# A change to a kernel

A Trainium2 kernel in raw Bass. Each change is traced through the code before it is run; then its result is given, and at the end why.

## The kernel

This version passes the check below. Parts that the changes do not touch are left out, as marked.

~~~python
import concourse.bass as bass
# ... lines 2 to 9 stand in the diff
    B, T, E = out.shape
    TT = T // P
    NT = B * TT
    GP = 16
    C0, C1, C2 = (a.shape[1] // B for a in (x0, x1, x2))
    T1, T2 = idx1.shape[0] // GP, idx2.shape[0] // GP
    EM = w0t.shape[1]
# ... lines 17 to 23 stand in the diff
    TOPK = 2
    NTILE = TOPK * NT + NE - 1
    ROW = E + 2
    ID, GATE = E, E + 1
    EPS = 1e-5
# ... lines 29 to 34 stand in the diff
        def sb(name, shape, dt=fp32):
            return ctx.enter_context(nc.sbuf_tensor(name, shape, dt))
        def ps(name, shape):
            return ctx.enter_context(nc.psum_tensor(name, shape, fp32))
# ... lines 39 to 61 stand in the diff
        lng_b = sb("lng_b", [P, E])
# ... lines 63 to 70 stand in the diff
            def part(shape, dt=fp32):
# ... lines 72 to 77 stand in the diff
                if dt != fp32:
                    a = a.bitcast(dt)
                names = "abcd"[:len(shape) - 1]
                if len(shape) == 2:
                    return a
# ... lines 83 to 98 stand in the diff
        st1 = sb("st1", [P, TT, 6])
        mv1 = sb("mv1", [P, TT, 2])
        rs1 = sb("rs1", [P, TT])
# ... lines 102 to 113 stand in the diff
        onT = sb("onT", [KH, 2 * T])
# ... lines 115 to 132 left out
        iota = sb("iota", [P, NTILE])
# ... lines 134 to 164 left out
        BK = ps("BK", [P, 8, 512])
        S, ST, M0, M1 = BK[:, 0:HU, :], BK[:, HU:2 * HU, :], BK[:, 6, :], BK[:, 7, :]
        H = [BK[:, 2 * p:2 * p + 2, :].rearrange("p b n -> p (b n)")[:, 0:FF] for p in range(2)]
# ... lines 168 to 195 stand in the diff
        def moe_loads(sp):
            sp.wait_ge(s["r_tab"], 1)
            sp.wait_ge(s["sc2"], 16 * NT)
            sp.wait_ge(s["sc1"], 16 * NT)
# ... lines 200 to 288 left out
        def moe_vector(dve):
            done = [0]
# ... lines 291 to 378 left out
        def moe_gpsimd(pool):
# ... lines 380 to 382 left out
            pool.wait_ge(s["pool_r"], B)
# ... lines 384 to 386 left out
            pool.wait_ge(s["r_gate2"], 1)
# ... lines 388 to 394 stand in the diff
                pool.wait_ge(s["m_y"], t + 1)
                pool.wait_ge(s[f"m_meta{p}"], 16 * k + 16)
                wait_prev(pool, s["m_add"], 16 * t)
                nc.gpsimd.tensor_tensor(yg8[p][:, :], ysum[p][:, :], meta[p][:, 1:2].to_broadcast([P, E]),
                                        ALU.mult).then_inc(s["m_yg"], 1)
# ... lines 400 to 410 left out
            with pool.Fori(1, NTILE // 2) as k:
                add(2 * k, k, 0)
                add(2 * k + 1, k, 1)
            add(NTILE - 1, NTILE // 2, 0, more=False)
# ... lines 415 to 430 stand in the diff
                (lnb_b[:, :], ln_b.partition_broadcast(P)),
            ]
# ... lines 433 to 466 stand in the diff
                last.then_inc(s["pe_xT"], 1)
# ... lines 468 to 474 stand in the diff
                    last = nc.tensor.matmul(M0[0:T2, EM:2 * EM], x12T[:, at + c * T2:at + (c + 1) * T2],
# ... lines 476 to 486 stand in the diff
                for c in range(TT):
                    o = M0[:, c * E:(c + 1) * E]
                    nc.tensor.matmul(o, y01[:, c * P:(c + 1) * P], wfa[:, :], start=True, stop=False)
                    last = nc.tensor.matmul(o, y2[:, c * P:(c + 1) * P], wfb[:, :], start=False, stop=True)
                last.then_inc(s["pe_h"], 1)
            def f_x1T(n):
                pe.wait_ge(s["dve_x1"], n + 1)
                for c in range(2):
                    for t in range(TT):
# ... lines 496 to 552 stand in the diff
                    pe.wait_ge(s["dve_v"], i + 1)
                pe.wait_ge(s["act_exp"], U * i + u + 1)
# ... lines 555 to 560 left out
            def b_oT(j, t):
                if t == 0:
                    pe.wait_ge(s["act_oT"], U * j + U)
                else:
                    pe.wait_ge(s["dve_on"], TT * j + t)
                for u in range(U):
                    last = transpose(M1[:, u * HU * 32:(u + 1) * HU * 32], oT[:, u, t * P:(t + 1) * P], HU * 32)
                last.then_inc(s["pe_oT"], 1)
            def b_onT(j):
                pe.wait_ge(s["dve_on"], TT * j + TT)
                for c in range(2):
                    for t in range(TT):
                        f = on[:, t, :, :].rearrange("p h d -> p (h d)")
                        last = transpose(M1[0:KH, (c * TT + t) * P:(c * TT + t + 1) * P],
                                         f[:, c * KH:(c + 1) * KH], P)
                last.then_inc(s["pe_onT"], 1)
            def b_y(j):
# ... lines 578 to 584 left out
            def b_x2T(j):
                pe.wait_ge(s["dve_x2"], j + 1)
                for c in range(2):
                    for t in range(TT):
                        last = transpose(M1[0:KH, (c * TT + t) * P:(c * TT + t + 1) * P],
                                         x2c[:, t, c * KH:(c + 1) * KH], P)
                last.then_inc(s["pe_x2T"], 1)
            def b_lg(j):
                pe.wait_ge(s["act_x2T"], j + 1)
# ... lines 594 to 597 left out
                                                start=(c == 0), stop=(c == 1))
# ... lines 599 to 676 stand in the diff
        def _(act):
            act.wait_ge(s["ld_const"], n_const)
# ... lines 679 to 690 stand in the diff
                wait_prev(act, s["pe_h"], n)
                nc.scalar.activation(y01[:, :], M0[:, 0:T], ACT.Identity, bias=bias01[:, :])
                nc.scalar.activation(y2[0:EM, :], M0[0:EM, T:2 * T], ACT.Identity, bias=bias2[:, :]) \
                    .then_inc(s["act_y"], 1)
            def f_x1T(n):
                act.wait_ge(s["pe_x1T"], n + 1)
# ... lines 697 to 714 stand in the diff
                nc.scalar.activation(pT[u % 2][:, :, :], ST[:, :, :], ACT.Exp).then_inc(s["act_exp"], 1)
            def a_oT(i, u):
                act.wait_ge(s["pe_pv"], U * i + u + 1)
                if u == 0:
                    wait_prev(act, s["pe_oT"], TT * i)
                nc.scalar.activation(oT[:, u, :], M1[0:HU * 32, 0:T], ACT.Copy).then_inc(s["act_oT"], 1)
            def b_onT(j):
                act.wait_ge(s["pe_onT"], j + 1)
                wait_prev(act, s["pe_yat"], j)
                nc.scalar.activation(onT[:, :], M1[0:KH, :], ACT.Copy).then_inc(s["act_onT"], 1)
            def b_x2T(j):
                act.wait_ge(s["pe_x2T"], j + 1)
                wait_prev(act, s["pe_lg"], j)
                nc.scalar.activation(x2T[:, :], M1[0:KH, :], ACT.Copy).then_inc(s["act_x2T"], 1)
            def step(i, p, tok, att, clo):
# ... lines 730 to 774 stand in the diff
                last.then_inc(done_st, 1)
                apart(dve)
# ... lines 777 to 785 left out
            def f_h(n):
                dve.wait_ge(s["pe_h"], n + 1)
                dst = hr[:, ds(TT * n, TT), :]
# ... lines 789 to 791 left out
                dve.wait_ge(s["dve_h"], n + 1)
# ... lines 793 to 795 left out
            def f_x1(n):
                dve.wait_ge(s["pool_rs1"], n + 1)
# ... lines 798 to 808 stand in the diff
                nc.vector.tensor_copy(v[p][:, :, :, 0:HD],
                                      M0[:, 0:TT * E].rearrange("p (t h d) -> p t h d", t=TT, d=HD)) \
# ... lines 811 to 827 stand in the diff
                    wait_prev(dve, s["pe_onT"], j)
                m = M1[:, 0:HEADS * 32].rearrange("p (h d) -> p h d", d=32)
                nc.vector.reciprocal(rden[:, t, :], m[:, :, HD]).then_inc(s["dve_rden"], 1)
                dve.wait_ge(s["dve_rden"], TT * j + t + 1)
# ... lines 832 to 834 left out
            def b_yb(j):
# ... lines 836 to 858 left out
            def b_lg(j):
                dve.wait_ge(s["pe_lg"], j + 1)
                nc.vector.tensor_copy(lg[:, ds(TT * j, TT), :], M1[:, 0:TT * NE].rearrange("p (t e) -> p t e", e=NE)) \
# ... lines 862 to 899 stand in the diff
        def _(pool):
# ... lines 901 to 905 left out
                .then_inc(s["pool_init"], 1)
# ... lines 907 to 915 stand in the diff
                                             bass.IndirectOffsetOnAxis(i1[:, g:g + 1], 0)).then_inc(s["ga1"], 16)
            pool.wait_ge(s["ld_idx0"], 16)
            for c in range(TT):
                for g in range(GP):
# ... lines 920 to 930 stand in the diff
                    .then_inc(s["pool_xs"], 1)
            def rsqrt(rs, mv, var, ready, free, added, done, n):
                pool.wait_ge(ready, n + 1)
                wait_prev(pool, free, n)
# ... lines 935 to 944 stand in the diff
                    rsqrt(rs1, mv1, var1, s["dve_mv1"], s["dve_x1"], s["pool_var1"], s["pool_rs1"], n)
                if clo:
                    hj = hr[:, ds(TT * j, TT), :]
                    pool.wait_ge(s["dve_yn"], j + 1)
                    nc.gpsimd.tensor_tensor(yg[:, :, :], yn[:, :, :], lng_b[:, :].unsqueeze(1).to_broadcast([P, TT, E]),
                                            ALU.mult).then_inc(s["pool_ln"], 1)
                    pool.wait_ge(s["pool_ln"], 2 * j + 1)
                    nc.gpsimd.tensor_tensor(yl[:, :, :], yg[:, :, :], lnb_b[:, :].unsqueeze(1).to_broadcast([P, TT, E]),
                                            ALU.add).then_inc(s["pool_ln"], 1)
# ... lines 954 to 960 stand in the diff
            over_images(pool, step)
# ... lines 962 to 973 left out
def kernel(**inputs):
# ... lines 975 to 980 left out
    B, C, H, _ = x.shape
    T, P = 256, 128
# ... lines 983 to 987 left out
    arrays = {
# ... lines 989 to 995 left out
        "ew1": a["L0_ffn_W1"], "eb1": a["L0_ffn_b1"], "ew2": a["L0_ffn_W2"], "eb2": a["L0_ffn_b2"],
# ... lines 997 to 1003 stand in the diff
    nc = bacc.Bacc("TRN2", target_bir_lowering=False, num_devices=1)
# ... lines 1005 to 1010 left out
~~~

## The check

Each version is built for the chip and then run in the instruction-level simulator with its race detector on. The run must end, and the outputs must be finite and agree with the reference within bounds. A version can fail by a data race, a semaphore race, a deadlock, NaN or inf, wrong values, a read of memory that it has not written, or a refusal by the build. The simulator fills memory that was never written with NaN and refuses most reads of bytes that still belong to an earlier tile. The race detector takes semaphore waits and drains, with what follows from them, as order. Queue order serves between TensorE's matmuls and transposes, except in the row-tile case below; on another engine it does not order a compute instruction's write after an earlier compute instruction's read, whatever the distance. It also counts as data races, when nothing orders them, two engines on one PSUM bank and 32-partition quadrant, reads included; two matmuls from different row tiles of one tiling mode into one bank and quadrant; and two Pool instructions in which different Q7 cores both read or both write the same 16 partitions, the cores being counted from each operand's start partition. A wait on an engine's compute instruction covers its earlier compute instructions. Most reads of SBUF or PSUM bytes last written under another tensor's name are refused, padding included.

## Change 1, to the kernel above

~~~diff
--- before.py
+++ after.py
@@ -2,8 +2,8 @@
 from concourse import mybir
 from contextlib import ExitStack
 def vit_tower(nc, x0, x1, x2, w0t, w1t, w2t, b012, wft, bf, idx0, idx1, idx2, w_qkv, w_out, b_out, ln_g, ln_b,
-              wrt, ew1, eb1, ew2, eb2, c_ident, c_tri, c_interp1, c_interp2, c_kone, c_iota, out):
-    fp32, i32 = mybir.dt.float32, mybir.dt.int32
+              wrt, ew1, eb1, ew2, eb2, c_ident, c_tri, c_interp1, c_interp2, c_iota, out):
+    fp32, bf16, i32 = mybir.dt.float32, mybir.dt.bfloat16, mybir.dt.int32
     ALU, ACT, AX = mybir.AluOpType, mybir.ActivationFunctionType, mybir.AxisListType
     ds = bass.ds
     P = 128
@@ -17,7 +17,11 @@
     KH = E // 2
     HD, HEADS = 16, E // 16
     U, HU = 4, HEADS // 4
-    G = HEADS // 4
+    HH = HEADS // 2
+    NPART = 3
+    QPART, KPART = (0, 0, 1, 1, 0, 2), (0, 1, 0, 1, 2, 0)
+    KS = len(QPART) * HD
+    KM = KS + NPART
     NX1, NX2 = GP * C1 // KH, GP * C2 // KH
     NE, DM, FF = ew1.shape
     FC = FF // P
@@ -29,6 +33,8 @@
     SCALE = 1.0 / HD ** 0.5
     HILO = 512 // P
     xs_d = nc.dram_tensor("slot_rows", (NTILE * P, ROW), fp32).ap()
+    g2_d = nc.dram_tensor("level2_patches", (idx2.shape[0], x2.shape[1]), fp32).ap()
+    qk_d = nc.dram_tensor("qk_parts", (2, 2, NPART, E, T), bf16).ap()
     acc_d = nc.dram_tensor("acc_rows", (NT * P + P, E), fp32).ap()
     ctx = ExitStack()
     with ctx:
@@ -39,23 +45,22 @@
         def sem(name):
             return ctx.enter_context(nc.semaphore(name))
         ident = sb("ident", [P, P])
+        ident16 = sb("ident16", [P, P], bf16)
         tri = sb("tri", [P, P])
         ones = sb("ones", [P, P])
-        kone = sb("kone", [P, 1])
         mhalf = sb("mhalf", [P, TT])
         epsc = sb("epsc", [P, TT])
-        m1c = sb("m1c", [T1, T])
-        m2c = sb("m2c", [T2, T])
-        w0s = sb("w0s", [GP * C0, EM])
+        bd = sb("bd", [P, P])
+        rr = sb("rr", [P, T])
+        bd2 = sb("bd2", [P, EM])
+        rr2 = sb("rr2", [P, T])
         w1s = sb("w1s", [KH, NX1, EM])
         w2s = sb("w2s", [KH, NX2, EM])
         bias01 = sb("bias01", [P, 1])
         bias2 = sb("bias2", [EM, 1])
         wfa = sb("wfa", [P, E])
         wfb = sb("wfb", [EM + 1, E])
-        wq = sb("wq", [KH, 2, G * P])
-        wk = sb("wk", [KH, 2, G * P])
-        wv = sb("wv", [KH, 2, E])
+        wqkv = sb("wqkv", [KH, 2, 3 * E])
         wo = sb("wo", [KH, 2, E])
         wr = sb("wr", [KH, 2, NE])
         bout_b = sb("bout_b", [P, E])
@@ -63,8 +68,11 @@
         lnb_b = sb("lnb_b", [P, E])
         i0 = sb("i0", [P, TT, GP], i32)
         i1 = sb("i1", [T1, GP], i32)
-        i2 = sb("i2", [T2, GP], i32)
-        n_shared = GP * B * (C2 + C1 + TT * C0)
+        i2 = sb("i2", [P, T2 * GP // P], i32)
+        g1 = sb("g1", [T1, GP, B * C1])
+        g0 = sb("g0", [P, TT, GP, B * C0])
+        g2 = sb("g2", [P, T2 * GP // P, B * C2])
+        n_shared = 17000
         shared = sb("shared", [P, n_shared])
         def carve():
             at = [0]
@@ -72,6 +80,8 @@
                 n = 1
                 for d in shape[1:]:
                     n *= d
+                if dt == bf16:
+                    n //= 2
                 a = shared[0:shape[0], at[0]:at[0] + n]
                 at[0] += n
                 assert at[0] <= n_shared
@@ -83,16 +93,10 @@
                 return a.rearrange(f"p ({' '.join(names)}) -> p {' '.join(names)}",
                                    **dict(zip(names[1:], shape[2:])))
             return part
-        early = carve()
-        g2 = early([T2, GP, B * C2])
-        g1 = early([T1, GP, B * C1])
-        g0 = early([P, TT, GP, B * C0])
         xs0 = sb("xs0", [P, TT, GP, C0])
         xs1 = sb("xs1", [T1, GP, C1])
-        xs2 = sb("xs2", [T2, GP, C2])
-        x0T = sb("x0T", [GP * C0, T])
+        xs2 = [sb(f"xs2{p}", [T2, GP, C2]) for p in range(2)]
         x12T = sb("x12T", [KH, NX1 * T1 + NX2 * T2])
-        o12 = sb("o12", [T1, 2 * EM])
         y01 = sb("y01", [P, T])
         y2 = sb("y2", [EM + 1, T])
         hr = sb("hr", [P, NT, E])
@@ -102,12 +106,17 @@
         var1 = sb("var1", [P, TT])
         xn1 = sb("xn1", [P, TT, E])
         x1T = sb("x1T", [KH, 2, T])
-        qT = [sb(f"qT{p}", [P, G, T]) for p in range(2)]
-        kT = [sb(f"kT{p}", [P, G, T]) for p in range(2)]
+        early = carve()
+        qk = early([KH, 2, NPART, 2, T], bf16)
+        qkr = [early([KH, 2 * T]) for which in range(2)]
+        qs = [early([KM, HEADS, T], bf16) for p in range(2)]
+        ks = [early([KM, HEADS, T], bf16) for p in range(2)]
         v = [sb(f"v{p}", [P, TT, HEADS, 2 * HD]) for p in range(2)]
-        negmax = sb("negmax", [P, TT, HEADS, 32])
-        qa = sb("qa", [P, G, T])
-        pT = [sb(f"pT{p}", [P, HU, 2 * T]) for p in range(2)]
+        negmax = sb("negmax", [P, TT, HEADS])
+        nmr = sb("nmr", [P, 2, TT, HH])
+        nm = sb("nm", [P, 2, TT, NPART, HH], bf16)
+        nmT = sb("nmT", [NPART * HH, 2, T], bf16)
+        pT = [early([P, HU, 2 * T]) for p in range(2)]
         oT = sb("oT", [HU * 32, U, T])
         rden = sb("rden", [P, TT, HEADS])
         on = sb("on", [P, TT, HEADS, HD])
@@ -168,28 +177,35 @@
         XT = [BK[:, 4 + p, :] for p in range(2)]
         Y = [BK[:, 6 + p, 0:E] for p in range(2)]
         names = ("ld_const ld_idx0 ld_idx1 ld_idx2 ga0 ga1 ga2 ld_w dve_init pool_init pool_zero ld_pad pool_xs "
-                 "pe_xT pe_o12 pe_y pe_h pe_x1T pe_q01 pe_q2k0 pe_k12 pe_v pe_s pe_nmT pe_st pe_pv "
-                 "pe_oT pe_onT pe_yat pe_x2T pe_lg act_xT act_o12 act_y act_x1T act_q01 act_q2k0 act_exp "
-                 "act_oT act_onT act_x2T dve_max dve_qa dve_on dve_rden dve_h dve_st1 dve_mv1 dve_x1 dve_k12 dve_v "
+                 "pe_xT pe_o12 pe_y pe_h pe_x1T pe_q pe_k pe_v pe_s pe_nmT pe_st pe_pv "
+                 "pe_oT pe_onT pe_yat pe_x2T pe_lg act_xT act_o12 act_y act_x1T act_q act_k act_nmT act_exp "
+                 "act_oT act_onT act_x2T dve_max dve_nmp dve_nm dve_on dve_rden dve_h dve_st1 dve_mv1 dve_x1 dve_q dve_k dve_q3 dve_k3 pool_q pool_k dve_v "
                  "dve_yb dve_st2 dve_mv2 dve_yn dve_st3 dve_mv3 dve_x2 dve_lg pool_rs1 pool_rs2 pool_rs3 "
-                 "pool_var1 pool_var2 pool_var3 pool_ln pool_h2 pool_r st_acc "
+                 "ld_xs20 ld_xs21 st_g2 st_qk0 st_qk1 ld_qk0 ld_qk1 ld_mx0 ld_mx1 pool_var1 pool_var2 pool_var3 pool_ln pool_h2 pool_r st_acc "
                  "r_dve r_ls r_exp r_cnt pe_rank pe_tot r_slot r_gate1 r_gate2 r_tab sc1 sc2 "
                  "m_x0 m_x1 m_wa0 m_wa1 m_wb0 m_wb1 m_b0 m_b1 m_tr m_xT m_s1 m_gelu m_s2 m_y m_yg m_add m_meta0 m_meta1 out_done").split()
         s = {n: sem(n) for n in names}
-        n_const = 20 * 16
+        N_QK = 16 * 2 * len(QPART)
+        n_const = 16 * 16
         block = ctx.enter_context(nc.Block())
         def over_images(eng, step):
             step(-1, 1, True, False, False)
             step(0, 0, True, True, False)
             step(1, 1, True, True, True)
             step(2, 0, True, True, True)
-            with eng.Fori(1, (B - 2) // 2) as k:
+            with eng.Fori(1, B // 2 - 2) as k:
                 step(2 * k + 1, 1, True, True, True)
                 step(2 * k + 2, 0, True, True, True)
+            step(B - 3, (B - 3) % 2, True, True, True)
+            step(B - 2, (B - 2) % 2, True, True, True)
             step(B - 1, (B - 1) % 2, False, True, True)
             step(B, B % 2, False, False, True)
         def apart(eng):
             eng.wait_ge(s["ld_const"], n_const)
+        def more(n):
+            return not isinstance(n, int) or n + 1 < B
+        def half(i, p):
+            return (i - p) // 2
         def wait_prev(eng, which, count):
             if not (isinstance(count, int) and count <= 0):
                 eng.wait_ge(which, count)
@@ -388,7 +404,7 @@
             for t in range(NT):
                 nc.gpsimd.indirect_dma_start(xs_d, bass.IndirectOffsetOnAxis(slot[1][:, t:t + 1], 0),
                                              xrow[:, t, :], None).then_inc(s["sc2"], 16)
-            pool.wait_ge(s["st_acc"], 16 * B)
+            pool.wait_ge(s["st_acc"], 16)
             def load_meta(t, p):
                 pool.dma_start(meta[p][:, :], xs_d[ds(t * P, P), E:ROW]).then_inc(s[f"m_meta{p}"], 16)
             def add(t, k, p, more=True):
@@ -415,16 +431,15 @@
         @block.sync
         def _(sp):
             sp.dma_start(i0[:, :, :], idx0.rearrange("(c p g) -> p c g", c=TT, g=GP)).then_inc(s["ld_idx0"], 16)
-            sp.dma_start(i2[:, :], idx2.rearrange("(p g) -> p g", g=GP)).then_inc(s["ld_idx2"], 16)
+            sp.dma_start(i2[:, :], idx2.rearrange("(p c) -> p c", p=P)).then_inc(s["ld_idx2"], 16)
             sp.dma_start(i1[:, :], idx1.rearrange("(p g) -> p g", g=GP)).then_inc(s["ld_idx1"], 16)
             consts = [
-                (ident[:, :], c_ident), (tri[:, :], c_tri), (kone[:, :], c_kone), (m1c[:, :], c_interp1),
-                (m2c[:, :], c_interp2), (iota[:, :], c_iota), (w0s[:, :], w0t),
+                (ident[:, :], c_ident), (tri[:, :], c_tri), (iota[:, :], c_iota),
                 (w1s[:, :, :], w1t.rearrange("(c p) e -> p c e", p=KH)),
                 (w2s[:, :, :], w2t.rearrange("(c p) e -> p c e", p=KH)),
                 (bias01[:, :], b012[0:P, :]), (bias2[:, :], b012[P:P + EM, :]),
                 (wfa[:, :], wft[0:P, :]), (wfb[0:EM, :], wft[P:E, :]), (wfb[EM:EM + 1, :], bf),
-                (wv[:, :, :], w_qkv[:, 2 * E:3 * E].rearrange("(c p) n -> p c n", p=KH)),
+                (wqkv[:, :, :], w_qkv.rearrange("(c p) n -> p c n", p=KH)),
                 (wo[:, :, :], w_out.rearrange("(c p) n -> p c n", p=KH)),
                 (wr[:, :, :], wrt.rearrange("(c p) n -> p c n", p=KH)),
                 (bout_b[:, :], b_out.partition_broadcast(P)), (lng_b[:, :], ln_g.partition_broadcast(P)),
@@ -433,34 +448,65 @@
             for dst, src in consts:
                 sp.dma_start(dst, src).then_inc(s["ld_const"], 16)
             sp.wait_ge(s["dve_init"], 1)
-            for dst, at in ((wq, 0), (wk, E)):
-                for c in range(2):
-                    sp.dma_start(dst[:, c, :].rearrange("p (h d) -> p h d", d=32)[:, :, 0:HD],
-                                 w_qkv[c * KH:(c + 1) * KH, at:at + E].rearrange("p (h d) -> p h d", d=HD)) \
-                        .then_inc(s["ld_w"], 16)
+            for dst, src in ((bd[0:GP * C0, 0:EM], w0t), (rr[P - T1:P, :], c_interp1), (rr2[0:T2, :], c_interp2)):
+                sp.dma_start(dst, src).then_inc(s["ld_w"], 16)
             sp.wait_ge(s["pool_init"], 3)
             sp.dma_start(xs_d.rearrange("(t p) n -> p t n", p=P),
                          padrow[:, :].unsqueeze(1).to_broadcast([P, NTILE, ROW])).then_inc(s["ld_pad"], 16)
             sp.dma_start(acc_d[NT * P:NT * P + P, :], padrow[:, 0:E]).then_inc(s["ld_pad"], 16)
-            with sp.Fori(0, B) as j:
-                sp.wait_ge(s["pool_r"], j + 1)
-                sp.dma_start(acc_d[ds(j * T, T), :].rearrange("(t p) e -> p t e", p=P),
-                             hr[:, ds(TT * j, TT), :]).then_inc(s["st_acc"], 16)
+            def a_mx(i, p, v):
+                sp.wait_ge(s["act_nmT"], 2 * i + v + 1)
+                for part in range(NPART):
+                    sp.dma_start(qs[p][KS + part:KS + part + 1, v * HH:(v + 1) * HH, :],
+                                 nmT[part * HH:(part + 1) * HH, v, :]).then_inc(s[f"ld_mx{p}"], 16)
+            def f_qk(n, p, m):
+                sp.wait_ge(s["dve_k3"], n + 1)
+                wait_prev(sp, s["pe_st"], U * (n - 1))
+                sp.dma_start(qk_d[p].rearrange("a b (c r) t -> r a b c t", r=KH), qk[:, :, :, :, :]) \
+                    .then_inc(s[f"st_qk{p}"], 16)
+                sp.wait_ge(s[f"st_qk{p}"], 16 * m + 16)
+                for dst, a, parts in ((qs[p], 0, QPART), (ks[p], 1, KPART)):
+                    for r, b in enumerate(parts):
+                        sp.dma_start(dst[r * HD:(r + 1) * HD, :, :],
+                                     qk_d[p, a, b].rearrange("(h d) t -> d h t", d=HD)) \
+                            .then_inc(s[f"ld_qk{p}"], 16)
+            def f_xs2(n, p):
+                wait_prev(sp, s["pe_xT"], n - 1)
+                sp.dma_start(xs2[p][:, :, :], g2_d.rearrange("(t g) (b c) -> b t g c", g=GP, c=C2)[ds(n, 1)]
+                             .rearrange("a t g c -> (a t) g c")).then_inc(s[f"ld_xs2{p}"], 16)
+            def step(i, p, tok, att, clo):
+                if tok and more(i + 1):
+                    f_xs2(i + 2, p)
+                if att:
+                    a_mx(i, p, 0)
+                    a_mx(i, p, 1)
+                if tok:
+                    f_qk(i + 1, 1 - p, half(i + 1, 1 - p))
+            sp.wait_ge(s["ga2"], 16 * (T2 * GP // P))
+            sp.dma_start(g2_d.rearrange("(p c) n -> p c n", p=P), g2[:, :, :]).then_inc(s["st_g2"], 16)
+            sp.wait_ge(s["st_g2"], 16)
+            f_xs2(0, 0)
+            over_images(sp, step)
+            sp.wait_ge(s["pool_r"], B)
+            sp.dma_start(acc_d[0:NT * P, :].rearrange("(t p) e -> p t e", p=P), hr[:, :, :]).then_inc(s["st_acc"], 16)
             moe_loads(sp)
         @block.tensor
         def _(pe):
             pe.wait_ge(s["ld_const"], n_const)
-            pe.wait_ge(s["ld_w"], 64)
-            pe.wait_ge(s["dve_init"], 2)
+            pe.wait_ge(s["ld_w"], 48)
+            pe.wait_ge(s["dve_init"], 3)
             def transpose(dst, src, n):
                 return nc.tensor.matmul(dst, src, ident[0:n, 0:n], start=True, stop=True, is_transpose=True)
-            def f_xT(n):
+            def f_xT(n, p):
+                if isinstance(n, int) and n == 0:
+                    pe.wait_ge(s["pool_xs"], 1)
+                    pe.wait_ge(s["ld_xs20"], 16)
                 for c in range(TT):
                     transpose(M0[0:GP * C0, c * P:(c + 1) * P], xs0[:, c, :, :].rearrange("p g c -> p (g c)"), P)
                 f = xs1[:, :, :].rearrange("p g c -> p (g c)")
                 for c in range(NX1):
                     transpose(M0[0:KH, T + c * T1:T + (c + 1) * T1], f[:, c * KH:(c + 1) * KH], T1)
-                f = xs2[:, :, :].rearrange("p g c -> p (g c)")
+                f = xs2[p][:, :, :].rearrange("p g c -> p (g c)")
                 at = T + NX1 * T1
                 for c in range(NX2):
                     last = transpose(M0[0:KH, at + c * T2:at + (c + 1) * T2], f[:, c * KH:(c + 1) * KH], T2)
@@ -468,7 +514,7 @@
             def f_o12(n):
                 pe.wait_ge(s["act_xT"], n + 1)
                 for c in range(NX1):
-                    nc.tensor.matmul(M0[0:T1, 0:EM], x12T[:, c * T1:(c + 1) * T1], w1s[:, c, :],
+                    nc.tensor.matmul(M0[P - T1:P, 0:EM], x12T[:, c * T1:(c + 1) * T1], w1s[:, c, :],
                                      start=(c == 0), stop=(c == NX1 - 1))
                 at = NX1 * T1
                 for c in range(NX2):
@@ -476,11 +522,9 @@
                                             w2s[:, c, :], start=(c == 0), stop=(c == NX2 - 1))
                 last.then_inc(s["pe_o12"], 1)
             def f_y(n):
-                apart(pe)
                 pe.wait_ge(s["act_o12"], n + 1)
-                nc.tensor.matmul(M0[0:EM, 0:T], w0s[:, :], x0T[:, :], start=True, stop=True)
-                nc.tensor.matmul(M0[EM:2 * EM, 0:T], o12[:, 0:EM], m1c[:, :], start=True, stop=True)
-                nc.tensor.matmul(M0[0:EM, T:2 * T], o12[0:T2, EM:2 * EM], m2c[:, :], start=True, stop=True) \
+                nc.tensor.matmul(M0[:, 0:T], bd[:, :], rr[:, :], start=True, stop=True)
+                nc.tensor.matmul(M0[0:EM, T:2 * T], bd2[:, :], rr2[:, :], start=True, stop=True) \
                     .then_inc(s["pe_y"], 1)
             def f_h(n):
                 pe.wait_ge(s["act_y"], n + 1)
@@ -496,57 +540,47 @@
                         last = transpose(M0[0:KH, (c * TT + t) * P:(c * TT + t + 1) * P],
                                          xn1[:, t, c * KH:(c + 1) * KH], P)
                 last.then_inc(s["pe_x1T"], 1)
-            def project(dst, w, g):
-                for c in range(2):
-                    last = nc.tensor.matmul(dst, w[:, c, g * P:(g + 1) * P], x1T[:, c, :],
-                                            start=(c == 0), stop=(c == 1))
-                return last
-            def f_q01(n):
-                pe.wait_ge(s["act_x1T"], n + 1)
-                project(M0[:, 0:T], wq, 0)
-                project(M0[:, T:2 * T], wq, 1).then_inc(s["pe_q01"], 1)
-            def f_q2k0(n):
-                pe.wait_ge(s["act_q01"], n + 1)
-                project(M0[:, 0:T], wq, 2)
-                project(M0[:, T:2 * T], wk, 0).then_inc(s["pe_q2k0"], 1)
-            def f_k12(n):
-                pe.wait_ge(s["act_q2k0"], n + 1)
-                project(M0[:, 0:T], wk, 1)
-                project(M0[:, T:2 * T], wk, 2).then_inc(s["pe_k12"], 1)
+            def f_qk(n, which, free, done):
+                pe.wait_ge(free, n + 1)
+                for h in range(2):
+                    at = which * E + h * KH
+                    for c in range(2):
+                        last = nc.tensor.matmul(M0[0:KH, h * T:(h + 1) * T], wqkv[:, c, at:at + KH], x1T[:, c, :],
+                                                start=(c == 0), stop=(c == 1))
+                last.then_inc(done, 1)
             def f_v(n):
-                pe.wait_ge(s["dve_k12"], n + 1)
+                pe.wait_ge(s["dve_k"], n + 1)
                 for t in range(TT):
                     for c in range(2):
                         last = nc.tensor.matmul(M0[:, t * E:(t + 1) * E], x1T[:, c, t * P:(t + 1) * P],
-                                                wv[:, c, :], start=(c == 0), stop=(c == 1))
+                                                wqkv[:, c, 2 * E:3 * E], start=(c == 0), stop=(c == 1))
                 last.then_inc(s["pe_v"], 1)
             def a_s(i, p, u):
                 if u == 0:
-                    pe.wait_ge(s["act_q2k0"], i + 1)
-                    pe.wait_ge(s["dve_k12"], i + 1)
+                    pe.wait_ge(s[f"ld_qk{p}"], N_QK * half(i, p) + N_QK)
                 wait_prev(pe, s["dve_max"], U * i + u)
                 for t in range(TT):
                     for a in range(HU):
-                        g, r = divmod(HU * u + a, 4)
-                        rows = slice(32 * r, 32 * r + 32)
-                        last = nc.tensor.matmul(S[:, a, t * T:(t + 1) * T], qT[p][rows, g, t * P:(t + 1) * P],
-                                                kT[p][rows, g, :], start=True, stop=True)
+                        h = HU * u + a
+                        last = nc.tensor.matmul(S[:, a, t * T:(t + 1) * T], qs[p][0:KS, h, t * P:(t + 1) * P],
+                                                ks[p][0:KS, h, :], start=True, stop=True)
                 last.then_inc(s["pe_s"], 1)
-            def a_nmT(i, g):
-                pe.wait_ge(s["dve_max"], U * i + g + 2)
+            def a_nmT(i, v):
+                pe.wait_ge(s["dve_nm"], 2 * i + v + 1)
                 for t in range(TT):
-                    last = transpose(M1[:, t * P:(t + 1) * P],
-                                     negmax[:, t, 4 * g:4 * g + 4, :].rearrange("p h d -> p (h d)"), P)
+                    last = nc.tensor.matmul(M1[0:NPART * HH, t * P:(t + 1) * P],
+                                            nm[:, v, t, :, :].rearrange("p a h -> p (a h)"), ident16[:, :],
+                                            start=True, stop=True)
                 last.then_inc(s["pe_nmT"], 1)
             def a_st(i, p, u):
-                pe.wait_ge(s["dve_qa"], G * i + min(u + 1, G))
+                if u % 2 == 0:
+                    pe.wait_ge(s[f"ld_mx{p}"], 16 * NPART * (2 * half(i, p) + u // 2 + 1))
                 wait_prev(pe, s["act_exp"], U * i + u)
                 for t in range(TT):
                     for a in range(HU):
-                        g, r = divmod(HU * u + a, 4)
-                        rows = slice(32 * r, 32 * r + 32)
-                        last = nc.tensor.matmul(ST[:, a, t * T:(t + 1) * T], kT[p][rows, g, t * P:(t + 1) * P],
-                                                qa[rows, g, :], start=True, stop=True)
+                        h = HU * u + a
+                        last = nc.tensor.matmul(ST[:, a, t * T:(t + 1) * T], ks[p][:, h, t * P:(t + 1) * P],
+                                                qs[p][:, h, :], start=True, stop=True)
                 last.then_inc(s["pe_st"], 1)
             def a_pv(i, p, u):
                 if u == 0:
@@ -599,78 +633,74 @@
                 last.then_inc(s["pe_lg"], 1)
             def step(i, p, tok, att, clo):
                 n, j = i + 1, i - 1
+                if tok:
+                    f_xT(n, 1 - p)
+                if clo:
+                    b_oT(j, 0)
                 if att:
                     a_s(i, p, 0)
                 if clo:
-                    b_oT(j, 0)
+                    b_oT(j, 1)
+                if tok:
+                    f_o12(n)
                 if att:
                     a_s(i, p, 1)
                 if clo:
-                    b_oT(j, 1)
+                    b_onT(j)
+                if tok:
+                    f_y(n)
                 if att:
                     if clo:
-                        pe.wait_ge(s["dve_on"], TT * j + TT)
-                    if tok:
-                        pe.wait_ge(s["dve_v"], n)
-                        pe.wait_ge(s["pool_xs"], n + 1)
+                        pe.wait_ge(s["act_onT"], j + 1)
                     a_nmT(i, 0)
-                if tok:
-                    if not att:
-                        pe.wait_ge(s["pool_xs"], n + 1)
-                    f_xT(n)
+                    a_s(i, p, 2)
+                if tok:
+                    f_h(n)
+                if clo:
+                    if att:
+                        pe.wait_ge(s["act_nmT"], 2 * i + 1)
+                    b_y(j)
+                if att:
+                    a_s(i, p, 3)
+                    pe.wait_ge(s["dve_yb"], j + 1) if clo else pe.wait_ge(s["act_nmT"], 2 * i + 1)
+                    a_nmT(i, 1)
+                if tok:
+                    f_x1T(n)
                 if att:
                     a_st(i, p, 0)
-                    a_s(i, p, 2)
-                if tok:
-                    f_o12(n)
+                if tok:
+                    f_qk(n, 0, s["act_x1T"], s["pe_q"])
+                if att:
+                    pe.wait_ge(s["act_nmT"], 2 * i + 2)
+                    a_pv(i, p, 0)
+                    a_st(i, p, 1)
+                if tok:
+                    f_qk(n, 1, s["dve_q"], s["pe_k"])
+                if att:
+                    pe.wait_ge(s["act_oT"], U * i + 1)
+                    a_pv(i, p, 1)
+                    a_st(i, p, 2)
+                if clo:
+                    pe.wait_ge(s["act_oT"], U * i + 2) if att else pe.wait_ge(s["dve_yb"], j + 1)
+                    b_x2T(j)
+                if att:
+                    pe.wait_ge(s["act_x2T"], j + 1) if clo else pe.wait_ge(s["act_oT"], U * i + 2)
+                    a_pv(i, p, 2)
+                    a_st(i, p, 3)
+                if tok:
+                    f_v(n)
                 if clo:
                     if att:
-                        pe.wait_ge(s["dve_qa"], G * i + 1)
-                    b_onT(j)
-                if att:
-                    pe.wait_ge(s["act_onT"], j + 1) if clo else pe.wait_ge(s["dve_qa"], G * i + 1)
-                    a_nmT(i, 1)
-                    a_st(i, p, 1)
-                if tok:
-                    f_y(n)
-                if att:
-                    pe.wait_ge(s["dve_qa"], G * i + 2)
-                    a_pv(i, p, 0)
-                    a_s(i, p, 3)
-                if clo:
-                    if att:
-                        pe.wait_ge(s["act_oT"], U * i + 1)
-                    b_y(j)
-                if tok:
-                    f_h(n)
-                if att:
-                    pe.wait_ge(s["dve_yb"], j + 1) if clo else pe.wait_ge(s["act_oT"], U * i + 1)
-                    a_nmT(i, 2)
-                    a_st(i, p, 2)
-                    pe.wait_ge(s["dve_qa"], G * i + 3)
-                    a_pv(i, p, 1)
-                    a_st(i, p, 3)
-                if tok:
-                    f_x1T(n)
-                if att:
-                    pe.wait_ge(s["act_oT"], U * i + 2)
-                    a_pv(i, p, 2)
-                if tok:
-                    f_q01(n)
-                    f_q2k0(n)
-                if att:
-                    pe.wait_ge(s["act_oT"], U * i + 3)
+                        pe.wait_ge(s["act_oT"], U * i + 3)
+                    b_lg(j)
+                if att:
+                    pe.wait_ge(s["dve_lg"], j + 1) if clo else pe.wait_ge(s["act_oT"], U * i + 3)
                     a_pv(i, p, 3)
                 if tok:
-                    f_k12(n)
-                if clo:
-                    pe.wait_ge(s["act_oT"], U * i + 4) if att else pe.wait_ge(s["dve_yb"], j + 1)
-                    b_x2T(j)
-                    b_lg(j)
-                if tok:
-                    f_v(n)
-                if clo and att:
-                    pe.wait_ge(s["dve_lg"], j + 1)
+                    pe.wait_ge(s["dve_v"], n + 1)
+                    if more(n):
+                        pe.wait_ge(s["pool_xs"], n + 2)
+                        pe.wait_ge(s[f"ld_xs2{p}"], 16 * half(n + 1, p) + 16)
             over_images(pe, step)
             moe_tensor(pe)
         @block.scalar
@@ -679,12 +709,12 @@
             def f_xT(n):
                 act.wait_ge(s["pe_xT"], n + 1)
                 wait_prev(act, s["pe_y"], n)
-                nc.scalar.activation(x0T[:, :], M0[0:GP * C0, 0:T], ACT.Copy)
+                nc.scalar.activation(rr[0:GP * C0, :], M0[0:GP * C0, 0:T], ACT.Copy)
                 nc.scalar.activation(x12T[:, :], M0[0:KH, T:2 * T], ACT.Copy).then_inc(s["act_xT"], 1)
             def f_o12(n):
                 act.wait_ge(s["pe_o12"], n + 1)
-                nc.scalar.activation(o12[:, 0:EM], M0[0:T1, 0:EM], ACT.Copy)
-                nc.scalar.activation(o12[0:T2, EM:2 * EM], M0[0:T2, EM:2 * EM], ACT.Copy) \
+                nc.scalar.activation(bd[P - T1:P, EM:2 * EM], M0[P - T1:P, 0:EM], ACT.Copy)
+                nc.scalar.activation(bd2[0:T2, :], M0[0:T2, EM:2 * EM], ACT.Copy) \
                     .then_inc(s["act_o12"], 1)
             def f_y(n):
                 act.wait_ge(s["pe_y"], n + 1)
@@ -697,18 +727,15 @@
                 wait_prev(act, s["pe_v"], n)
                 nc.scalar.activation(x1T[:, :, :].rearrange("p c t -> p (c t)"), M0[0:KH, :], ACT.Copy) \
                     .then_inc(s["act_x1T"], 1)
-            def f_q01(n, p):
-                act.wait_ge(s["pe_q01"], n + 1)
-                wait_prev(act, s["pe_s"], U * (n - 1))
-                wait_prev(act, s["pe_st"], U * (n - 1))
-                wait_prev(act, s["dve_qa"], G * (n - 1))
-                nc.scalar.activation(qT[p][:, 0:2, :].rearrange("p g t -> p (g t)"), M0[:, :], ACT.Copy,
-                                     scale=SCALE).then_inc(s["act_q01"], 1)
-            def f_q2k0(n, p):
-                act.wait_ge(s["pe_q2k0"], n + 1)
-                nc.scalar.activation(qT[p][:, 2, :], M0[:, 0:T], ACT.Copy, scale=SCALE)
-                nc.scalar.activation(kT[p][:, 0, :], M0[:, T:2 * T], ACT.Identity, bias=kone[:, :]) \
-                    .then_inc(s["act_q2k0"], 1)
+            def f_qk(n, p, which, scale, ready, done):
+                act.wait_ge(ready, n + 1)
+                if which == 0:
+                    wait_prev(act, s[f"st_qk{1 - p}"], 16 * half(n + 1, 1 - p))
+                nc.scalar.activation(qk[:, which, 0, :, :].rearrange("p h t -> p (h t)"), M0[0:KH, :], ACT.Copy,
+                                     scale=scale).then_inc(done, 1)
+            def a_nmT(i, v):
+                act.wait_ge(s["pe_nmT"], 2 * i + v + 1)
+                nc.scalar.activation(nmT[:, v, :], M1[0:NPART * HH, 0:T], ACT.Copy).then_inc(s["act_nmT"], 1)
             def a_exp(i, u):
                 act.wait_ge(s["pe_st"], U * i + u + 1)
                 wait_prev(act, s["pe_pv"], U * i + u - 1)
@@ -730,45 +757,49 @@
                 n, j = i + 1, i - 1
                 if tok:
                     f_xT(n)
+                    f_o12(n)
+                if clo:
+                    b_onT(j)
+                if tok:
+                    f_y(n)
+                if att:
+                    a_nmT(i, 0)
+                    a_nmT(i, 1)
+                if tok:
+                    f_x1T(n)
                 if att:
                     a_exp(i, 0)
                 if tok:
-                    f_o12(n)
-                if clo:
-                    b_onT(j)
-                if att:
+                    f_qk(n, 1 - p, 0, SCALE, s["pe_q"], s["act_q"])
+                if att:
+                    a_oT(i, 0)
                     a_exp(i, 1)
                 if tok:
-                    f_y(n)
-                if att:
-                    a_oT(i, 0)
+                    f_qk(n, 1 - p, 1, 1.0, s["pe_k"], s["act_k"])
+                if att:
+                    a_oT(i, 1)
                     a_exp(i, 2)
-                    a_oT(i, 1)
+                if clo:
+                    b_x2T(j)
+                if att:
+                    a_oT(i, 2)
                     a_exp(i, 3)
-                if tok:
-                    f_x1T(n)
-                if att:
-                    a_oT(i, 2)
-                if tok:
-                    f_q01(n, 1 - p)
-                    f_q2k0(n, 1 - p)
-                if att:
                     a_oT(i, 3)
-                if clo:
-                    b_x2T(j)
             over_images(act, step)
             moe_scalar(act)
         @block.vector
         def _(dve):
-            nc.vector.memset(wq[:, :, :], 0.0)
-            nc.vector.memset(wk[:, :, :], 0.0).then_inc(s["dve_init"], 1)
+            for a in (bd, rr, bd2):
+                nc.vector.memset(a[:, :], 0.0)
+            nc.vector.memset(rr2[:, :], 0.0).then_inc(s["dve_init"], 1)
             for p in range(2):
                 nc.vector.memset(v[p][:, :, :, :], 1.0)
-            nc.vector.memset(negmax[:, :, :, :], 0.0)
+                nc.vector.memset(ks[p][KS:KM, :, :], 1.0)
             nc.vector.memset(ones[:, :], 1.0)
             nc.vector.memset(y2[EM:EM + 1, :], 1.0).then_inc(s["dve_init"], 1)
             dve.wait_ge(s["dve_init"], 2)
             dve.wait_ge(s["ld_const"], n_const)
+            nc.vector.tensor_copy(ident16[:, :], ident[:, :]).then_inc(s["dve_init"], 1)
             def norm_stats(src, st, mv, done_st, done_mv, n):
                 for t in range(TT):
                     last = nc.vector.bn_stats(st[:, t, :], src(t))
@@ -798,11 +829,16 @@
                 wait_prev(dve, s["pe_x1T"], n)
                 normalize(lambda t: xn1[:, t, :], lambda t: hr[:, ds(TT * n + t, 1), :].rearrange("p a e -> p (a e)"),
                           mv1, rs1).then_inc(s["dve_x1"], 1)
-            def f_k12(n, p):
-                dve.wait_ge(s["pe_k12"], n + 1)
-                wait_prev(dve, s["pe_st"], U * (n - 1))
-                nc.vector.tensor_scalar(kT[p][:, 1:3, :].rearrange("p g t -> p (g t)"), M0[:, :], kone[:, :],
-                                        None, ALU.add).then_inc(s["dve_k12"], 1)
+            def f_qk(n, which, scale, ready, done):
+                dve.wait_ge(ready, n + 1)
+                nc.vector.scalar_tensor_tensor(qkr[which][:, :], M0[0:KH, :], scale,
+                                               qk[:, which, 0, :, :].rearrange("p h t -> p (h t)"),
+                                               ALU.mult, ALU.subtract).then_inc(done, 1)
+            def f_qk3(n, which, ready, done):
+                dve.wait_ge(ready, n + 1)
+                nc.vector.tensor_tensor(qk[:, which, 2, :, :].rearrange("p h t -> p (h t)"), qkr[which][:, :],
+                                        qk[:, which, 1, :, :].rearrange("p h t -> p (h t)"),
+                                        ALU.subtract).then_inc(done, 1)
             def f_v(n, p):
                 dve.wait_ge(s["pe_v"], n + 1)
                 wait_prev(dve, s["pe_pv"], U * (n - 1))
@@ -811,17 +847,21 @@
                     .then_inc(s["dve_v"], 1)
             def a_max(i, u):
                 dve.wait_ge(s["pe_s"], U * i + u + 1)
-                if u == 0:
-                    wait_prev(dve, s["pe_nmT"], G * i)
-                nc.vector.tensor_reduce(negmax[:, :, HU * u:HU * u + HU, HD].rearrange("p t h -> p h t"),
+                nc.vector.tensor_reduce(negmax[:, :, HU * u:HU * u + HU].rearrange("p t h -> p h t"),
                                         S[:, :, :].rearrange("p a (t k) -> p a t k", t=TT), AX.X, ALU.max,
                                         negate=True).then_inc(s["dve_max"], 1)
-            def a_qa(i, p, g):
-                dve.wait_ge(s["pe_nmT"], G * i + g + 1)
-                if g == 0:
-                    wait_prev(dve, s["pe_st"], U * i)
-                nc.vector.tensor_tensor(qa[:, g, :], M1[:, 0:T], qT[p][:, g, :], ALU.add) \
-                    .then_inc(s["dve_qa"], 1)
+            def a_nm(i, v):
+                dve.wait_ge(s["dve_max"], U * i + 2 * v + 2)
+                wait_prev(dve, s["pe_nmT"], 2 * i)
+                m, at = negmax[:, :, v * HH:(v + 1) * HH], NPART * (2 * i + v)
+                nc.vector.tensor_copy(nm[:, v, :, 0, :], m).then_inc(s["dve_nmp"], 1)
+                dve.wait_ge(s["dve_nmp"], at + 1)
+                nc.vector.tensor_tensor(nmr[:, v, :, :], m, nm[:, v, :, 0, :], ALU.subtract).then_inc(s["dve_nmp"], 1)
+                dve.wait_ge(s["dve_nmp"], at + 2)
+                nc.vector.tensor_copy(nm[:, v, :, 1, :], nmr[:, v, :, :]).then_inc(s["dve_nmp"], 1)
+                dve.wait_ge(s["dve_nmp"], at + 3)
+                nc.vector.tensor_tensor(nm[:, v, :, 2, :], nmr[:, v, :, :], nm[:, v, :, 1, :], ALU.subtract) \
+                    .then_inc(s["dve_nm"], 1)
             def b_on(j, t):
                 dve.wait_ge(s["pe_oT"], TT * j + t + 1)
                 if t == 0:
@@ -862,38 +902,41 @@
                     .then_inc(s["dve_lg"], 1)
             def step(i, p, tok, att, clo):
                 n, j = i + 1, i - 1
+                if clo:
+                    b_on(j, 0)
                 if att:
                     a_max(i, 0)
                 if clo:
-                    b_on(j, 0)
+                    b_on(j, 1)
                 if att:
                     a_max(i, 1)
-                if clo:
-                    b_on(j, 1)
-                if att:
-                    a_qa(i, p, 0)
+                    a_nm(i, 0)
                     a_max(i, 2)
-                    a_qa(i, p, 1)
+                if tok:
+                    f_h(n)
+                if clo:
+                    b_yb(j)
+                if att:
                     a_max(i, 3)
-                if clo:
-                    b_yb(j)
-                if tok:
-                    f_h(n)
-                if att:
-                    a_qa(i, p, 2)
+                    a_nm(i, 1)
+                if tok:
+                    f_x1(n)
                 if clo:
                     b_yn(j)
                 if tok:
-                    f_x1(n)
+                    f_qk(n, 0, SCALE, s["act_q"], s["dve_q"])
                 if clo:
                     b_stats(j)
                 if tok:
-                    f_k12(n, 1 - p)
+                    f_qk3(n, 0, s["pool_q"], s["dve_q3"])
+                    f_qk(n, 1, 1.0, s["act_k"], s["dve_k"])
                 if clo:
                     b_x2(j)
+                if tok:
+                    f_qk3(n, 1, s["pool_k"], s["dve_k3"])
+                    f_v(n, 1 - p)
+                if clo:
                     b_lg(j)
-                if tok:
-                    f_v(n, 1 - p)
             over_images(dve, step)
             moe_vector(dve)
         @block.gpsimd
@@ -907,9 +950,9 @@
             nc.gpsimd.iota(xrow[:, :, ID].bitcast(i32), [[P, NT]], base=0, channel_multiplier=1) \
                 .then_inc(s["pool_init"], 1)
             pool.wait_ge(s["ld_idx2"], 16)
-            for g in range(GP):
-                nc.gpsimd.indirect_dma_start(g2[:, g, :], None, x2,
-                                             bass.IndirectOffsetOnAxis(i2[:, g:g + 1], 0)).then_inc(s["ga2"], 16)
+            for c in range(T2 * GP // P):
+                nc.gpsimd.indirect_dma_start(g2[:, c, :], None, x2,
+                                             bass.IndirectOffsetOnAxis(i2[:, c:c + 1], 0)).then_inc(s["ga2"], 16)
             pool.wait_ge(s["ld_idx1"], 16)
             for g in range(GP):
                 nc.gpsimd.indirect_dma_start(g1[:, g, :], None, x1,
@@ -920,11 +963,10 @@
                     nc.gpsimd.indirect_dma_start(g0[:, c, g, :], None, x0,
                                                  bass.IndirectOffsetOnAxis(i0[:, c, g:g + 1], 0)) \
                         .then_inc(s["ga0"], 16)
-            for k, n in (("ga2", GP), ("ga1", GP), ("ga0", TT * GP)):
+            for k, n in (("ga1", GP), ("ga0", TT * GP)):
                 pool.wait_ge(s[k], 16 * n)
             def f_xs(n):
                 wait_prev(pool, s["pe_xT"], n)
-                nc.gpsimd.tensor_copy(xs2[:, :, :], g2[:, :, ds(n * C2, C2)])
                 nc.gpsimd.tensor_copy(xs1[:, :, :], g1[:, :, ds(n * C1, C1)])
                 nc.gpsimd.tensor_copy(xs0[:, :, :, :].rearrange("p t g c -> p (t g) c"),
                                       g0[:, :, :, ds(n * C0, C0)].rearrange("p t g c -> p (t g) c")) \
@@ -935,10 +977,16 @@
                 nc.gpsimd.tensor_tensor(var[:, :], mv[:, :, 1], epsc[:, :], ALU.add).then_inc(added, 1)
                 pool.wait_ge(added, n + 1)
                 nc.gpsimd.tensor_tensor(rs[:, :], var[:, :], mhalf[:, :], ALU.pow).then_inc(done, 1)
+            def f_qk2(n, which, ready, done):
+                pool.wait_ge(ready, n + 1)
+                nc.gpsimd.tensor_copy(qk[:, which, 1, :, :].rearrange("p h t -> p (h t)"), qkr[which][:, :]) \
+                    .then_inc(done, 1)
             def step(i, p, tok, att, clo):
                 n, j = i + 1, i - 1
-                if tok:
-                    f_xs(n)
+                if isinstance(n, int) and n == 0:
+                    f_xs(0)
+                if tok and more(n):
+                    f_xs(n + 1)
                 if clo:
                     rsqrt(rs2, mv2, var2, s["dve_mv2"], s["dve_yn"], s["pool_var2"], s["pool_rs2"], j)
                 if tok:
@@ -954,7 +1002,13 @@
                     pool.wait_ge(s["pool_ln"], 2 * j + 2)
                     nc.gpsimd.tensor_tensor(hj, hj, yl[:, :, :], ALU.add).then_inc(s["pool_h2"], 1)
                     pool.wait_ge(s["pool_h2"], j + 1)
+                if tok:
+                    f_qk2(n, 0, s["dve_q"], s["pool_q"])
+                if clo:
                     rsqrt(rs3, mv3, var3, s["dve_mv3"], s["dve_x2"], s["pool_var3"], s["pool_rs3"], j)
+                if tok:
+                    f_qk2(n, 1, s["dve_k"], s["pool_k"])
+                if clo:
                     pool.wait_ge(s["dve_x2"], j + 1)
                     nc.gpsimd.tensor_copy(xrow[:, ds(TT * j, TT), 0:E], x2c[:, :, :])
                     nc.gpsimd.tensor_tensor(hj, hj, x2c[:, :, :], ALU.add).then_inc(s["pool_r"], 1)
@@ -997,7 +1051,6 @@
         "c_ident": np.eye(P, dtype=np.float32), "c_tri": np.triu(np.ones((P, P), np.float32), 1),
         "c_interp1": _interpolation(a[k + "idx1"].size // 16, T),
         "c_interp2": _interpolation(a[k + "idx2"].size // 16, T),
-        "c_kone": (np.arange(P) % 32 == 16).astype(np.float32)[:, None],
         "c_iota": np.tile(np.arange(2 * B * T // P + 15, dtype=np.float32), (P, 1)),
     }
     arrays = {n: np.ascontiguousarray(v) for n, v in arrays.items()}
~~~

### Trace

1. The diff, hunk by hunk.
   - Signature and dtypes: `c_kone` goes from the signature, `bf16` comes in the dtype line below it.
   - Constants: `NPART`=3, `QPART`/`KPART` with six pairs, `KS`=96, `KM`=99, `HH`=`HEADS//2`.
   - DRAM: `g2_d`, `qk_d`.
   - SBUF: `ident16`, `bd`, `rr`, `bd2`, `rr2`, `wqkv`; `g0`/`g1`/`g2` leave `shared`; two `xs2`; `qk`, `qkr`, `qs`, `ks`, `pT` enter `shared`; `negmax` shrinks; `nmr`, `nm`, `nmT` are new.
   - Semaphores: `ld_qk0/1`, `ld_mx0/1`, `st_qk0/1`, `ld_xs20/21`, `dve_nmp` and others; `n_const` is 16*16.
   - `over_images`: two steps peeled; `more`, `half` added.
   - Sync: one `st_acc` store, and a per-image loop of DMAs.
   - TensorE, ScalarE, VectorE, Pool: new projections, three-part split, max transpose and orders over M0 (bank 6) and M1 (bank 7).

2. Sizes. `E`=192 fits `HEADS`=12, `KH`=96, `HU`=3, `TT`=2, `T`=256. In `shared`: `qk` 2*3*2*256/2 = 1536 floats, `qkr` 1024, `qs` 3072, `ks` 3072, `pT` 3072, in all 11776 of 17000. Outside `shared`, `g0`/`g1`/`g2` move out while `qT`, `kT`, `qa`, `pT` and the wide `negmax` leave. B is not printed, so no exact total forms; the two sides look similar.

3. Loop. With `Fori(1, B // 2 - 2)` the last k is B/2-3 and the last pair is B-5, B-4. The peeled B-3 and B-2 follow, so every image is met once, with parity p = i mod 2. `half(1,1)`=0, `half(2,0)`=1, `half(3,1)`=1: correct counts per parity.

4. Block-diagonal embedding. `bd`, `rr`, `bd2`, `rr2` are zeroed in full before `dve_init` reaches 1, and Sync waits for that before its three DMAs. ScalarE writes `bd[P - T1:P, EM:2 * EM]` after `pe_o12`, which follows TensorE's wait for `dve_init` 3. Could the rewrite pass the last read? `wait_prev(act, s["pe_y"], n)` in `f_xT` closes it. Rows that nobody fills hold zeros, so no NaN enters the product.

5. Three-part split, image n. ScalarE writes part 0 (`act_q`). VectorE reads M0 only after that and writes `qkr` (`dve_q`); Pool copies part 1 (`pool_q`); VectorE writes part 2 (`dve_q3`). M0 is never read by two engines at once, and TensorE refills it after `dve_q` or `dve_k`. `scalar_tensor_tensor` has one PSUM input, which is legal. Is rewriting `qk` and `qkr` safe? ScalarE waits `st_qk{1-p}` at 16*`half(n+1,1-p)`: n=1 gives `st_qk0` ≥ 16, n=2 gives `st_qk1` ≥ 16. That store waited for `dve_k3` of image n-1, so all earlier accesses are behind it.

6. DRAM round trip. The store into `qk_d[p]` is followed by `sp.wait_ge(s[f"st_qk{p}"], 16 * m + 16)`, then twelve loads. TensorE waits `N_QK * half(i, p) + N_QK`, 192 per image, the full total. Can loads for image n+2 disturb that wait for image n? They follow `pe_st` ≥ U*(n+1), which lies behind image n's wait. The same wait protects `qs`, `ks` and the reuse of `qk_d[p]`. Closed.

7. Max rows, VectorE part. `a_nm` waits `dve_nmp` at `at + 1`, `+2`, `+3` between its dependent instructions, with `at` = 3*(2i+v). Reuse of `nm` and `nmr` is behind `pe_nmT` ≥ 2i. `negmax` is rewritten by `a_max(i+1,0)` after a `pe_s` that TensorE reaches only after `dve_nm` 2i+2. Closed.

8. Max rows, DMA part. Sync runs `a_mx(i, p, 0)` and then `a_mx(i, p, 1)`. Each waits `act_nmT` ≥ 2i+v+1, then issues three DMAs, every one with `.then_inc(s[f"ld_mx{p}"], 16)`. Nothing between the two calls waits for the first three to land. TensorE in `a_st` waits `16 * NPART * (2 * half(i, p) + u // 2 + 1)`. For i=0: u=0 waits `ld_mx0` ≥ 48, u=2 waits ≥ 96.

   Question: can the second three be in flight at the wait for 48? TensorE's order is `a_nmT(i, 0)`, ..., `a_nmT(i, 1)`, `f_x1T(n)`, `a_st(i, p, 0)`. So `pe_nmT` 2 is raised before the wait for 48; ScalarE's `a_nmT(i, 1)` needs only that, raises `act_nmT` to 2, and Sync issues v=1. Nothing makes v=1 wait for the wait at 48. Up to 96 increments can be under way.

   The Trainium skill (DMA: Bandwidth & Descriptors) states that two DMAs in flight sharing one semaphore can satisfy the earlier threshold with the later one's partial completions, and that completion is not FIFO per issuing engine. So 48 can be made of v=1 increments while a v=0 row is still unwritten in `qs[p]` rows 96 to 98. The wait at 48 can be met by different increments. The parity split into `ld_mx0/1` separates images, not v=0 from v=1.

   The middle trip i=4 is the same: 48*(2*2+1)=240 awaited while increments to 288 are possible. The last image repeats it.

9. Is an order implied by another path? TensorE's only other waits before `a_st(i, p, 0)` are `dve_nm`, `act_nmT`, `dve_yb`, `dve_x1`, `act_exp`; none covers a `ld_mx` DMA. The wait at u=2 is a full total, but heads 0 to 5 are read at u=0 and u=1, before it. The finding stands.

10. Other groups. `ga2`, `ga1`, `ga0`, `ld_const`, `ld_w` are awaited at full totals. `xs2` has a semaphore per buffer: `f_xs2(n+1)` fills one parity, and its next fill follows `pe_xT`. The rewrite of `nmT` follows a `pe_nmT` that lies behind both `ld_mx` waits of the previous image.

11. Deadlock. A full step was followed. TensorE's `a_st(i, p, 0)` needs `a_mx`, which needs `a_nmT` on ScalarE, placed before `f_x1T`. Pool's `f_qk2(n, 0)` precedes `rsqrt(rs3...)`, while VectorE's `f_qk(n, 0)` precedes `b_stats`. Sync's `f_qk(i+1)` comes after both `a_mx(i)`. No cycle appears.

12. M1 and M0 hand-offs: `a_nmT(i,0)` waits `act_onT`, `b_y` waits `act_nmT`, `a_nmT(i,1)` waits `dve_yb`, `a_pv(i,p,0)` waits `act_nmT` 2i+2, `b_x2T` waits `act_oT`; `f_xT` of the next image follows `dve_v`. No bank conflict found.

13. Build matters left open: the DMA from `[6, 256]` into `[1, 6, 256]` has equal element counts, and `half` divides a loop expression. The printed lines show no refusal.

14. Weighing. The one fault found is the shared `ld_mx{p}`: two groups of three DMAs in flight, with a threshold at the first group's total. It is present from the first attention step, independent of data, and is a wait that different increments can meet. Stale max rows would be its consequence, but the ambiguity of the wait comes first. The forecast is a semaphore race on `ld_mx0`.

Verdict before the run: it fails with a semaphore race (chance of passing: 17 in 100).

### Result

The version failed with a semaphore race.

~~~text
SemaphoreRace: SP (I-105) increments semaphore 175:ld_mx0 from 48 to 64 and is not ordered after PE (I-652)'s wait for it >= 48, which can be met by SP (I-101) (incremented it to 16), SP (I-102) (incremented it to 32), SP (I-103) (incremented it to 48) and also by SP (I-102) (incremented it to 32), SP (I-103) (incremented it to 48) and this update: on hardware the wait may pass after either.
~~~

## Trying a fix

Step 8 found this fault: SP's I-101 to I-103 are the `v=0` rows, I-105 belongs to `v=1`, and PE's I-652 is the wait at 48 on `ld_mx0`. A repair can separate the halves; the parity split is unnecessary, so the two existing semaphores can serve them.

~~~diff
--- before.py
+++ after.py
@@ -459,5 +459,5 @@
                 for part in range(NPART):
                     sp.dma_start(qs[p][KS + part:KS + part + 1, v * HH:(v + 1) * HH, :],
-                                 nmT[part * HH:(part + 1) * HH, v, :]).then_inc(s[f"ld_mx{p}"], 16)
+                                 nmT[part * HH:(part + 1) * HH, v, :]).then_inc(s[f"ld_mx{v}"], 16)
             def f_qk(n, p, m):
                 sp.wait_ge(s["dve_k3"], n + 1)
@@ -575,5 +575,5 @@
             def a_st(i, p, u):
                 if u % 2 == 0:
-                    pe.wait_ge(s[f"ld_mx{p}"], 16 * NPART * (2 * half(i, p) + u // 2 + 1))
+                    pe.wait_ge(s[f"ld_mx{u // 2}"], 16 * NPART * i + 16 * NPART)
                 wait_prev(pe, s["act_exp"], U * i + u)
                 for t in range(TT):
~~~

Each semaphore now gains 48 per image, and TensorE waits for 48 * (i + 1). The next image's increments need `act_nmT` from a later `a_nmT`, which TensorE issues after both waits, so only the counted three DMAs can satisfy a wait. No semaphore or space is added. The remaining risk is a second fault that this race hid, perhaps in the later images or in the unprinted expert phase over `shared`. Chance of passing: 77 in 100.

The patched version passed the check.

The run confirms that splitting `ld_mx` by half removes the reported race and that no further fault appears in the check; the patched version was not run on a chip. The patch cures the fault: each wait now counts every increment that can have been issued on its semaphore by then. Separating the halves is one repair, not the only one: a single wait for the full total before `u=0`, or a second group that is issued only after the first has landed, would also be sound. It gives up nothing of the change, since both halves can still be in flight, and it adds no wait. The printed lines show no other place with this slip.

## Why change 1 failed

The deciding rule is in the message: a wait is sound only if an increment that it did not count, but that could stand in for a counted one, is ordered after it or after the increments that it counted. The Trainium skill on DMA gives the hardware basis. Before the change no DMA stood on this path: VectorE's `a_qa` added the maxima into `qa`, and TensorE waited on `dve_qa`.

A chip would be exposed too: `a_st` could read stale max rows in `qs[p]`. Not run.

The trace in hindsight. The forecast was right, and steps 8 and 14 decided it. Step 8's 48, 96, 240 and 288 recount correctly.

Step 9 is false where it says "TensorE's only other waits before `a_st(i, p, 0)` are" five names. The printed step also waits on `ld_qk{p}`, `dve_max`, `act_xT`, `act_o12`, `act_y` and others, and the `act_exp` wait of `a_st(i, p, 0)` stands after its `ld_mx` wait. None of those orders the second group, so the finding holds.

The runs settle the build doubts of step 13: the program was built, and the patched version passed with both constructs in place. It also passed with the space that step 2 left without an exact total.

To carry over. When DMA groups share a semaphore and a consumer waits at a partial total, check that the later group is ordered after that wait or after the increments that the wait counts; splitting by image parity does not separate groups within one image.
